# A change to a kernel

A Trainium2 kernel in Tile for eight cores. Each change is traced through the code before it is run; then its result is given, and at the end why.

## The inputs

From the reference program:

~~~python
kernel_name = 'mk_sandwich_d1_jaxref_r4_20619d'
~~~

The reference program's inputs, by name, type and shape, before any split over the cores:

~~~text
L0_attn_hidden_states: bfloat16 [2, 2048, 256]
L0_attn_wq: bfloat16 [256, 1024]
L0_attn_wk: bfloat16 [256, 1024]
L0_attn_wv: bfloat16 [256, 1024]
L0_attn_wo: bfloat16 [1024, 256]
L0_attn_rel_bias: bfloat16 [32, 16]
L0_ffn_gate_w: bfloat16 [8, 256]
L0_ffn_gate_b: bfloat16 [8]
L0_ffn_expert_w: bfloat16 [8, 256, 256]
L0_ffn_expert_b: bfloat16 [8, 256]
~~~

## The kernel

This version passes the check below.

~~~python
import math
import numpy as np
from concourse import bass, mybir
from concourse.kernels.custom_comms.mesh import (
    tile_mesh_allgather_device,
    tile_mesh_alltoall_device,
)
from concourse.masks import make_identity
F32 = mybir.dt.float32
F16 = mybir.dt.float16
BF16 = mybir.dt.bfloat16
I32 = mybir.dt.int32
U32 = mybir.dt.uint32
ACT = mybir.ActivationFunctionType
ALU = mybir.AluOpType
GROUPS = [list(range(8))]
EPS = 1e-5
def input_shard_spec():
    return {}
def _bucket(rel):
    nb = 16
    out = np.where(rel > 0, nb, 0)
    rp = np.abs(rel)
    safe = np.maximum(rp, 1).astype(np.float32)
    large = 8 + (
        np.log(safe / np.float32(8)) / np.float32(math.log(16.0)) * np.float32(8)
    ).astype(np.int32)
    large = np.minimum(large, 15)
    return out + np.where(rp < 8, rp, large)
def _onehot():
    rel = 255 - np.arange(512)
    m = np.zeros((32, 513), np.float32)
    m[_bucket(rel), np.arange(512)] = 1.0
    m[31, 512] = 1.0
    m[15, :] -= 1.0
    return m
def kernel(tc, ins, outs):
    nc = tc.nc
    x = ins["L0_attn_hidden_states"]
    wq, wk, wv, wo = (ins["L0_attn_" + n] for n in ("wq", "wk", "wv", "wo"))
    relb = ins["L0_attn_rel_bias"]
    gate_w, gate_b = ins["L0_ffn_gate_w"], ins["L0_ffn_gate_b"]
    ew, eb = ins["L0_ffn_expert_w"], ins["L0_ffn_expert_b"]
    out = outs[0]
    x_flat = x.rearrange("b s d -> (b s) d")
    out_flat = out.rearrange("b s d -> (b s) d")
    onehot = nc.inline_tensor(_onehot().astype(mybir.dt.np(BF16)), name="onehot_c")
    scratch = nc.dram_tensor("bias_scratch", [2, 512], BF16)
    pid = nc.sync.partition_id()
    from contextlib import ExitStack
    with ExitStack() as st:
        const = st.enter_context(tc.tile_pool(name="const", bufs=1))
        work = st.enter_context(tc.tile_pool(name="work", bufs=2))
        ptp = st.enter_context(tc.tile_pool(name="ptp", bufs=16))
        PS = bass.MemoryType.PSUM
        ps_acc = st.enter_context(tc.tile_pool(name="ps_acc", bufs=1, space=PS))
        ps_m = st.enter_context(tc.tile_pool(name="ps_m", bufs=2, space=PS))
        scores_pool = ExitStack()
        ps_s = scores_pool.enter_context(tc.tile_pool(name="ps_s", bufs=2, space=PS))
        ET = mybir.EngineType
        st.enter_context(
            tc.manual_schedule(engines={ET.PE, ET.Activation, ET.DVE, ET.SP, ET.Pool})
        )
        x_own = const.tile([128, 4, 256], BF16, name="x_own")
        def load_own(s):
            nc.sync.dma_start(
                out=x_own[:, s, :], in_=x_flat[bass.ds(pid * 128 + s * 1024, 128), :]
            )
        w_s = {}
        def load_w(n, w):
            t = const.tile([128, 2, 128], BF16, name="w_" + n)
            nc.sync.dma_start(
                out=t[:],
                in_=w[:, bass.ds(pid * 128, 128)].rearrange("(k p) f -> p k f", p=128),
            )
            w_s[n] = t
        load_own(0)
        load_own(1)
        rb = const.tile([32, 2], BF16, name="rb")
        nc.sync.dma_start(out=rb[:], in_=relb[:, bass.ds(pid * 2, 2)])
        load_w("k", wk)
        load_w("q", wq)
        load_w("v", wv)
        load_own(2)
        load_own(3)
        oh = const.tile([32, 513], BF16, name="oh")
        nc.scalar.dma_start(out=oh[:], in_=onehot[:, :])
        wz = const.tile([128, 512], BF16, name="wz")
        nc.vector.memset(wz[:], 0.0)
        eps_t = const.tile([128, 1], F32, name="eps_t")
        nc.vector.memset(eps_t[:], EPS)
        ident = const.tile([128, 128], F16, name="ident")
        make_identity(nc, ident[:])
        jflip = const.tile([128, 128], BF16, name="jflip")
        nc.gpsimd.memset(jflip[:], 0.0)
        nc.gpsimd.affine_select(
            out=jflip[:], in_=jflip[:], compare_op=ALU.not_equal, fill=1.0,
            base=-127, pattern=[[1, 128]], channel_multiplier=1,
        )
        identb = const.tile([128, 128], BF16, name="identb")
        nc.vector.tensor_copy(identb[:], ident[:])
        ones_f = const.tile([128, 1], F32, name="ones_f")
        nc.vector.memset(ones_f[:], 1.0)
        ones_h = const.tile([128, 1], F16, name="ones_h")
        nc.vector.memset(ones_h[:], 1.0)
        eb_s = const.tile([128, 8 * 256], BF16, name="eb_s")
        row0 = const.tile([128, 128], BF16, name="row0")
        wo_s = const.tile([128, 8, 256], BF16, name="wo_s")
        ew_s = const.tile([128, 8, 2, 256], BF16, name="ew_s")
        gw_s = const.tile([8, 256], BF16, name="gw_s")
        gb_s = const.tile([128, 8], BF16, name="gb_s")
        def late_loads():
            nc.sync.dma_start(out=wo_s[:], in_=wo.rearrange("(r p) d -> p r d", p=128))
            nc.sync.dma_start(
                out=ew_s[:], in_=ew.rearrange("e (h p) d -> p e h d", p=128)
            )
            nc.sync.dma_start(out=gw_s[:], in_=gate_w[:, :])
            nc.sync.dma_start(out=gb_s[:], in_=gate_b[None, :].to_broadcast([128, 8]))
            nc.gpsimd.memset(eb_s[:], 0.0)
            nc.sync.dma_start(
                out=eb_s[0:1, :], in_=eb.rearrange("e o -> (e o)")[None, :]
            )
            nc.gpsimd.memset(row0[:], 0.0)
            nc.gpsimd.memset(row0[0:1, :], 1.0)
        def rsqrt_act(dst, var):
            sd = work.tile([128, 1], F32, name="rs_sd")
            nc.scalar.activation(sd[:], var, ACT.Sqrt, bias=eps_t[:])
            nc.vector.reciprocal(dst, sd[:])
        def rsqrt_seed(dst, var, eps=EPS):
            v = work.tile([128, 1], F32, name="rs_v")
            h = work.tile([128, 1], F32, name="rs_h")
            nc.vector.tensor_scalar(v[:], var, eps, None, ALU.add)
            nc.vector.tensor_scalar(
                dst.bitcast(I32), v[:].bitcast(I32), -0.5, float(0x5F3759DF), ALU.mult, ALU.add
            )
            nc.vector.tensor_scalar(h[:], v[:], -0.5, None, ALU.mult)
            return h
        def rsqrt_newton(dst, h):
            t = work.tile([128, 1], F32, name="rs_t")
            for _ in range(3):
                nc.vector.scalar_tensor_tensor(
                    t[:], dst, h[:, 0:1], dst, ALU.mult, ALU.mult
                )
                nc.vector.scalar_tensor_tensor(dst, t[:], 1.5, dst, ALU.add, ALU.mult)
                yield
        def ln_stats(src, tag):
            stt = work.tile([128, 6], F32, name="l_st" + tag)
            mv = work.tile([128, 2], F32, name="l_mv" + tag)
            rs = work.tile([128, 1], F32, name="l_rs" + tag)
            nc.vector.bn_stats(stt[:], src)
            nc.vector.bn_aggr(mv[:], stt[:])
            return mv, rs
        def ln_apply(dst, src, mv, rs):
            nc.vector.tensor_scalar(
                dst, src, mv[:, 0:1], rs[:], ALU.subtract, ALU.mult
            )
        c_far = const.tile([128, 2], F32, name="c_far")
        et = const.tile([128, 2, 384], BF16, name="et")
        hk = const.tile([128, 2, 384], BF16, name="hk")
        def bias_table_a():
            pb = ps_acc.tile([128, 512], F32, name="acc0")
            nc.tensor.matmul(pb[0:2, :], rb[:], oh[:, 0:512], start=True, stop=True)
            eb2 = const.tile([2, 512], BF16, name="eb2")
            nc.scalar.activation(eb2[:], pb[0:2, :], ACT.Exp)
            nc.sync.dma_start(out=scratch[:, :], in_=eb2[:])
            for h in range(2):
                base = scratch[h, 0:384]
                ap = bass.AP(tensor=base.tensor, offset=base.offset, ap=[[1, 128], [1, 384]])
                nc.sync.dma_start(out=hk[:, h, :], in_=ap)
            pc = ps_m.tile([128, 256], F32, name="misc")
            for h in range(2):
                nc.tensor.matmul(
                    pc[:, h : h + 1], rb[:, h : h + 1].to_broadcast([32, 128]),
                    oh[:, 512:513], start=True, stop=True,
                )
            nc.scalar.activation(c_far[:], pc[:, 0:2], ACT.Exp)
        def bias_table_b():
            for h in range(2):
                pf = ps_acc.tile([128, 512], F32, name=f"acc{h}")
                nc.tensor.matmul(pf[:, 0:384], jflip[:], hk[:, h, :], start=True, stop=True)
                nc.vector.tensor_copy(et[:, h, :], pf[:, 0:384])
        xs = [const.tile([128, 2, 128], F16, name=f"xs{s}") for s in range(4)]
        xall = [const.tile([128, 8, 256], F16, name=f"xall{s}") for s in range(4)]
        stats = {}
        def tok_stats(s):
            stats[s] = ln_stats(x_own[:, s, :], f"x{s}")
        def tok_rs(s):
            mv, rs = stats[s]
            rsqrt_act(rs[:], mv[:, 1:2])
        xns = {}
        def tok_norm(s):
            mv, rs = stats[s]
            xns[s] = work.tile([128, 256], F16, name="p_xn")
            ln_apply(xns[s][:], x_own[:, s, :], mv, rs)
        def tok_send(s):
            pt = ps_m.tile([128, 2, 128], F16, name="misc")
            for k in range(2):
                nc.tensor.transpose(
                    pt[:, k, :], xns[s][:, k * 128 : (k + 1) * 128], ident[:]
                )
            nc.vector.tensor_copy(xs[s][:], pt[:])
            tile_mesh_allgather_device(
                tc, xall[s][:], xs[s][:].rearrange("p k t -> p (k t)"),
                "R P F -> S P R F", replica_groups=GROUPS,
            )
        def tok_background(s):
            tok_stats(s)
            yield
            mv, rs = stats[s]
            h = rsqrt_seed(rs[:], mv[:, 1:2])
            yield
            yield from rsqrt_newton(rs[:], h)
            tok_norm(s)
            yield
            yield
            yield from take()
            tok_send(s)
        def warm(n, dst=None):
            if dst is None:
                dst = ps_s.tile([128, 2, 512], F32, name="S")[:, 0, :]
            for _ in range(n):
                nc.tensor.matmul(dst, wz[:, 0:128], wz[:], start=True, stop=True)
        KT, QT, VL, VR = {}, {}, {}, {}
        for b in range(2):
            KT[b] = const.tile([128, 2048], F16, name=f"kt_{b}")
            QT[b] = const.tile([128, 2048], F16, name=f"qt_{b}")
            VL[b] = const.tile([128, 16, 2, 65], BF16, name=f"vl_{b}")
            VR[b] = const.tile([128, 16, 2, 65], BF16, name=f"vr_{b}")
            nc.gpsimd.memset(VL[b][:, :, :, 64:65], 1.0)
        def xslice(s, j):
            return xall[s][:, 2 * j : 2 * j + 2, :].rearrange(
                "p r (k t) -> p r k t", k=2
            )
        later = []
        room = [True]
        def take():
            while not room[0]:
                yield
            room[0] = False
        def proj(n, s, j, eng=None):
            b, o = s // 2, (s % 2) * 1024 + j * 256
            dst = (KT if n == "k" else QT)[b][:, o : o + 256]
            pp = ps_m.tile([128, 256], F32, name="misc")
            for k in range(2):
                nc.tensor.matmul(
                    pp[:], w_s[n][:, k, :], xslice(s, j)[:, :, k, :],
                    start=k == 0, stop=k == 1,
                )
            if eng is nc.scalar:
                nc.scalar.copy(dst, pp[:])
            else:
                later.append(lambda: nc.vector.tensor_copy(dst, pp[:]))
        def proj_v(s, j):
            b, t0 = s // 2, (s % 2) * 8 + j * 2
            pv = ps_m.tile([128, 2, 128], F32, name="misc")
            for t in range(2):
                for k in range(2):
                    nc.tensor.matmul(
                        pv[:, t, :], xslice(s, j)[:, t, k, :], w_s["v"][:, k, :],
                        start=k == 0, stop=k == 1,
                    )
            def evac():
                nc.vector.tensor_copy(
                    VL[b][:, t0 : t0 + 2, :, 0:64],
                    pv[:].rearrange("p t (h d) -> p t h d", h=2),
                )
                for h in range(2):
                    nc.gpsimd.tensor_scalar(
                        VR[b][:, t0 : t0 + 2, h, :], VL[b][:, t0 : t0 + 2, h, :],
                        c_far[:, h : h + 1], 0.0, ALU.mult, ALU.add,
                    )
            later.append(evac)
        def flush():
            while later:
                later.pop(0)()
        rall = const.tile([128, 64], F32, name="rall")
        sends = [const.tile([128, 8, 128], BF16, name=f"send{s}") for s in range(4)]
        recvs = [const.tile([128, 8, 128], BF16, name=f"recv{s}") for s in range(4)]
        def scores(b, qc, kp):
            s = ps_s.tile([128, 2, 512], F32, name="S")
            for j in range(2):
                kt = kp * 2 + j
                for h in range(2):
                    r = slice(h * 64, h * 64 + 64)
                    nc.tensor.matmul(
                        s[:, h, j * 256 : (j + 1) * 256],
                        KT[b][r, kt * 128 : (kt + 1) * 128],
                        QT[b][r, qc * 256 : (qc + 1) * 256],
                        start=True, stop=True,
                    )
            return s
        def expo(s):
            p = ptp.tile([128, 2, 512], BF16, name="P")
            nc.scalar.activation(p[:], s[:], ACT.Exp)
            return p
        def band(qc, kp, p):
            for j in range(2):
                kt = kp * 2 + j
                blocks = [q for q in (2 * qc, 2 * qc + 1) if abs(q - kt) <= 1]
                if blocks:
                    lo = j * 256 + (blocks[0] - 2 * qc) * 128
                    w = 128 * len(blocks)
                    c0 = (blocks[0] - kt) * 128 + 128
                    nc.vector.tensor_tensor(
                        p[:, :, lo : lo + w], p[:, :, lo : lo + w], et[:, :, c0 : c0 + w],
                        ALU.mult,
                    )
        def av(b, qc, kp, p, accs, first, last):
            for j in range(2):
                kt = kp * 2 + j
                for h in range(2):
                    for qb in range(2):
                        V = VR if kt - (2 * qc + qb) >= 2 else VL
                        c = (h * 2 + qb) * 65
                        for half in range(2):
                            r = slice(half * 64, half * 64 + 64)
                            if len(accs) == 1:
                                r = slice(0, 128)
                                if half:
                                    continue
                            nc.tensor.matmul(
                                accs[half][:, c : c + 65],
                                p[r, h, j * 256 + qb * 128 : j * 256 + (qb + 1) * 128],
                                V[b][r, kt, h, :],
                                start=first and j == 0 and h == 0 and qb == 0,
                                stop=last and j == 1,
                                skip_group_check=True,
                            )
        def finish(b, qc, accs):
            if len(accs) == 1:
                sm = accs[0][:, 0:260].rearrange("p (h q d) -> p h q d", h=2, q=2)
            else:
                tmp = work.tile([128, 260], F32, name="f_tmp")
                nc.vector.tensor_copy(tmp[:], accs[0][:, 0:260])
                sm = work.tile([128, 2, 2, 65], F32, name="f_sum")
                nc.vector.tensor_tensor(
                    sm[:].rearrange("p h q d -> p (h q d)"), tmp[:], accs[1][:, 0:260], ALU.add
                )
                yield
            i = (b * 8 + qc) * 4
            r = rall[:, i : i + 4]
            nc.vector.reciprocal(r, sm[:, :, :, 64].rearrange("p h q -> p (h q)"))
            o = work.tile([128, 2, 2, 64], BF16, name="f_o")
            nc.vector.tensor_tensor(
                o[:].rearrange("p q h d -> p h q d"),
                sm[:, :, :, 0:64],
                r.rearrange("p (h q) -> p h q", h=2)[:, :, :, None].to_broadcast([128, 2, 2, 64]),
                ALU.mult,
            )
            yield
            yield
            yield from take()
            s = b * 2 + qc // 4
            pt = ps_m.tile([128, 256], BF16, name="misc")
            for qb in range(2):
                nc.tensor.transpose(
                    pt[:, qb * 128 : (qb + 1) * 128],
                    o[:, qb].rearrange("p h d -> p (h d)"),
                    identb[:],
                )
            if b * 8 + qc < 15:
                yield
            q8 = (qc % 4) * 2
            nc.vector.tensor_copy(
                sends[s][:, q8 : q8 + 2, :].rearrange("p r t -> p (r t)"), pt[:]
            )
            if qc % 4 == 3:
                tile_mesh_alltoall_device(
                    tc, recvs[s][:], sends[s][:], replica_groups=GROUPS
                )
        x1 = const.tile([128, 4, 256], F32, name="x1")
        x2T = const.tile([128, 4, 2, 128], F16, name="x2T")
        psums = const.tile([128, 4, 2], F32, name="psums")
        pall = [const.tile([128, 8, 2], F32, name=f"pall{b}") for b in range(2)]
        pmine = [const.tile([128, 2], F32, name=f"pmine{b}") for b in range(2)]
        def out_proj(s):
            po = ps_m.tile([128, 256], F32, name="misc")
            for r in range(8):
                nc.tensor.matmul(
                    po[:], recvs[s][:, r, :], wo_s[:, r, :], start=r == 0, stop=r == 7
                )
            return po
        def pool_tokens(s, xn):
            bank = ps_m.tile([128, 512], F16, name="misc")
            pt = bank[:, 0:256].rearrange("p (k t) -> p k t", k=2)
            pq = bank[:, 256:260].bitcast(F32)
            for k in range(2):
                nc.tensor.matmul(
                    pq[:, k : k + 1], xn[:, k * 128 : (k + 1) * 128], ones_h[:],
                    start=True, stop=True,
                )
            for k in range(2):
                nc.tensor.transpose(pt[:, k, :], xn[:, k * 128 : (k + 1) * 128], ident[:])
            return pq, pt
        def pool_share(s, pq, pt):
            b = s // 2
            if s % 2 == 0:
                nc.vector.tensor_copy(psums[:, s, :], pq)
            else:
                nc.vector.tensor_tensor(pmine[b][:], pq, psums[:, s - 1, :], ALU.add)
                tile_mesh_allgather_device(
                    tc, pall[b][:], pmine[b][:], "R P F -> S P R F", replica_groups=GROUPS
                )
            nc.vector.tensor_copy(x2T[:, s, :, :], pt)
        def residual(s, po, rs):
            nc.vector.scalar_tensor_tensor(
                x1[:, s, :], po[:], rs[:, 0:1], x_own[:, s, :], ALU.mult, ALU.add
            )
        def shift(s, mv, rs):
            c = work.tile([128, 1], F32, name="po_c")
            nc.vector.tensor_tensor(c[:], mv[:, 0:1], rs[:], ALU.mult)
            nc.vector.tensor_scalar(
                x1[:, s, :], x1[:, s, :], c[:, 0:1], None, ALU.subtract
            )
        def post(s):
            def rsq(mv, rs):
                h = rsqrt_seed(rs[:], mv[:, 1:2])
                yield
                yield from rsqrt_newton(rs[:], h)
            yield from take()
            pp = out_proj(s)
            yield
            po = work.tile([128, 256], F32, name="po_s")
            nc.vector.tensor_copy(po[:], pp[:])
            yield
            mva, rsa = ln_stats(po[:], "a")
            yield
            yield from rsq(mva, rsa)
            residual(s, po, rsa)
            yield
            mv, rs = ln_stats(x1[:, s, :], "b")
            yield
            yield from rsq(mv, rs)
            xn = work.tile([128, 256], F16, name="po_xn")
            ln_apply(xn[:], x1[:, s, :], mv, rs)
            yield
            yield
            yield from take()
            pq, pt = pool_tokens(s, xn)
            yield
            pool_share(s, pq, pt)
            yield
            shift(s, mva, rsa)
        ewT = const.tile([128, 2, 8 * 256], BF16, name="ewT")
        gwT = const.tile([128, 2, 8], F32, name="gwT")
        gbz = const.tile([128, 8], F32, name="gbz")
        def expert_prep(e):
            pt = ps_m.tile([128, 2, 256], BF16, name="misc")
            for k in range(2):
                for h in range(2):
                    nc.tensor.transpose(
                        pt[:, k, h * 128 : (h + 1) * 128],
                        ew_s[:, e, h, k * 128 : (k + 1) * 128],
                        identb[:],
                    )
            later.append(
                lambda: nc.vector.tensor_copy(ewT[:, :, e * 256 : (e + 1) * 256], pt[:])
            )
        def gate_prep():
            pt = ps_m.tile([128, 2, 8], BF16, name="misc")
            for k in range(2):
                nc.tensor.transpose(
                    pt[:, k, :], gw_s[:, k * 128 : (k + 1) * 128], identb[0:8, 0:8]
                )
            def evac():
                nc.vector.tensor_scalar(gwT[:], pt[:], 1.0 / 2048, None, ALU.mult)
                nc.vector.memset(gbz[:], 0.0)
                nc.vector.tensor_copy(gbz[0:1, :], gb_s[0:1, :])
            later.append(evac)
        idxs, dgap = {}, {}
        def gate_sums(b):
            ps = work.tile([128, 2], F32, name="g_ps")
            nc.vector.tensor_reduce(
                ps[:], pall[b][:].rearrange("p r k -> p k r"), mybir.AxisListType.X, ALU.add
            )
            return ps
        def gate_mm(ps):
            pg = ps_m.tile([128, 2, 8], F32, name="misc")
            nc.tensor.matmul(pg[0:1, 0, :], ones_f[:], gbz[:], start=True, stop=False)
            for k in range(2):
                nc.tensor.matmul(
                    pg[0:1, 0, :], ps[:, k : k + 1], gwT[:, k, :], start=False, stop=k == 1
                )
            for k in range(2):
                nc.tensor.matmul(
                    pg[:, 1, :], ps[:, k : k + 1].to_broadcast([128, 128]), gwT[:, k, :],
                    start=k == 0, stop=k == 1,
                )
            return pg
        def gate_top(b, pg):
            top1 = work.tile([1, 8], F32, name="g_top1")
            idx = const.tile([1, 8], U32, name=f"g_idx{b}")
            nc.vector.max(top1[:], pg[0:1, 0, :])
            nc.vector.max_index(idx[:], top1[:], pg[0:1, 0, :])
            idxs[b] = idx
            lg = work.tile([128, 8], F32, name="g_lg")
            nc.vector.tensor_tensor(lg[:], pg[:, 1, :], gb_s[:], ALU.add)
            top = const.tile([128, 8], F32, name=f"g_top{b}")
            nc.vector.max(top[:], lg[:])
            d = const.tile([128, 1], F32, name=f"g_d{b}")
            nc.vector.tensor_tensor(d[:], top[:, 0:1], top[:, 1:2], ALU.subtract)
            dgap[b] = d
        nratio, epsg = {}, {}
        def gate_values(b):
            th = work.tile([128, 1], F32, name="g_th")
            nc.scalar.activation(th[:], dgap[b][:], ACT.Tanh, scale=0.5)
            yield
            yield
            g = work.tile([128, 1], F32, name="g_g")
            nc.vector.tensor_scalar(g[:], th[:], 1.0, None, ALU.add)
            rg = work.tile([128, 1], F32, name="g_rg")
            nc.vector.reciprocal(rg[:], g[:])
            nratio[b] = const.tile([128, 1], F32, name=f"g_ratio{b}")
            epsg[b] = const.tile([128, 1], F32, name=f"g_eps{b}")
            nc.vector.scalar_tensor_tensor(
                nratio[b][:], th[:], -1.0, rg[:], ALU.add, ALU.mult
            )
            nc.vector.scalar_tensor_tensor(
                epsg[b][:], rg[:], 4 * EPS, rg[:], ALU.mult, ALU.mult
            )
        fin = [const.tile([128, 2, 256], BF16, name=f"fin{b}") for b in range(2)]
        fall = [const.tile([128, 8, 512], BF16, name="fall0")]
        fall += [const.tile([128, 8, 256], BF16, name=f"fall{s}") for s in (2, 3)]
        def load_experts(engines, b):
            return nc.values_load_multi_w_load_instructions(
                idxs[b][0:1, 0:2], engines=engines, min_val=0, max_val=7
            )[1]
        def expert_mm(dst, s, sl):
            for k in range(2):
                nc.tensor.matmul(
                    dst, x2T[:, s, k, :], ewT[:, k, sl], start=k == 0, stop=False
                )
            nc.tensor.matmul(dst, row0[:], eb_s[:, sl], start=False, stop=True)
        hid = const.tile([128, 2, 2, 256], F32, name="hid")
        def hidden0():
            es = load_experts([ET.PE], 0)
            for s in range(2):
                for j in range(2):
                    yield from take()
                    ph = ps_m.tile([128, 256], F32, name="misc")
                    expert_mm(ph[:], s, bass.ds(es[j] * 256, 256))
                    yield
                    nc.vector.tensor_copy(hid[:, s, j, :], ph[:])
                    yield
        dummy = const.tile([128, 1], F32, name="dummy")
        def preload(func):
            nc.scalar.activation(dummy[:], ones_f[:], func)
        ge0 = const.tile([128, 2, 2, 256], F32, name="ge0")
        ge2 = const.tile([128, 8, 256], F32, name="ge2")
        ge3 = const.tile([128, 2, 256], F32, name="ge3")
        y = const.tile([128, 4, 256], F32, name="y")
        ymv = const.tile([128, 4, 2], F32, name="ymv")
        yrs = const.tile([128, 4], F32, name="yrs")
        def mix(s, ga, gb):
            nc.vector.scalar_tensor_tensor(
                y[:, s, :], gb, nratio[s // 2][:, 0:1], ga, ALU.mult, ALU.subtract
            )
        def mix_stats(s):
            stt = work.tile([128, 6], F32, name="y_st")
            nc.vector.bn_stats(stt[:], y[:, s, :])
            nc.vector.bn_aggr(ymv[:, s, :], stt[:])
        def out_row(s, eng):
            b = s // 2
            if eng is nc.gpsimd:
                nb = work.tile([128, 1], F32, name="y_nb")
                eng.tensor_tensor(nb[:], ymv[:, s, 0:1], yrs[:, s : s + 1], ALU.mult)
                eng.tensor_scalar(nb[:], nb[:], -1.0, 0.0, ALU.mult, ALU.add)
                eng.tensor_scalar(
                    y[:, s, :], y[:, s, :], yrs[:, s : s + 1], nb[:], ALU.mult, ALU.add
                )
            else:
                eng.tensor_scalar(
                    y[:, s, :], y[:, s, :], ymv[:, s, 0:1], yrs[:, s : s + 1],
                    ALU.subtract, ALU.mult,
                )
            eng.tensor_tensor(fin[b][:, s % 2, :], x1[:, s, :], y[:, s, :], ALU.subtract)
        def store(s, src):
            nc.sync.dma_start(
                out=out_flat[s * 1024 : (s + 1) * 1024, :].rearrange(
                    "(r p) d -> p r d", p=128
                ),
                in_=src,
            )
        warm(8)
        tok_stats(0)
        tok_rs(0)
        tok_norm(0)
        tok_stats(1)
        tok_send(0)
        warm(3)
        tok_rs(1)
        tok_norm(1)
        tok_send(1)
        bias_table_a()
        proj("k", 0, 0, nc.scalar)
        proj("q", 0, 0)
        flush()
        proj("k", 0, 1, nc.scalar)
        before = {
            0: [("k", 0, 2)], 1: [("k", 0, 3)], 2: [("q", 0, 1)],
            5: [("k", 1, 0)], 6: [("k", 1, 1)], 7: [("k", 1, 2)], 8: [("k", 1, 3)],
        }
        after = {}
        def put(i, f):
            after.setdefault(i, []).append(f)
        for i, j in enumerate((1, 2, 3, 4)):
            put(j, lambda i=i: proj_v(0, i))
        for j in range(4):
            put(8 + j, lambda j=j: proj_v(1, j))
        put(17, gate_prep)
        for n, i in enumerate((13, 20, 25, 32, 40, 48)):
            put(i, lambda n=n: proj("q", (n + 2) // 4, (n + 2) % 4))
        proj_list = [lambda: proj("q", 2, 0)]
        for s in (2, 3):
            for j in range(4):
                proj_list.append(lambda s=s, j=j: proj("k", s, j))
                proj_list.append(lambda s=s, j=j: proj_v(s, j))
        for n, f in enumerate(proj_list):
            put(27 + 2 * n, f)
        for n in range(7):
            put(67 + 7 * n, lambda n=n: proj("q", 2 + (n + 1) // 4, (n + 1) % 4))
        for e in range(8):
            put(62 + 2 * e, lambda e=e: expert_prep(e))
        order = [(0, q, k) for h in range(2) for q in range(2) for k in range(4 * h, 4 * h + 4)]
        order += [(0, q, k) for q in range(2, 8) for k in range(8)]
        order += [(1, q, k) for q in range(7) for k in range(8)]
        order += [(1, 7, k) for k in range(7, -1, -1)]
        av_order = [(0, q, k) for q in range(2) for k in range(8)] + order[16:]
        where = {o: i for i, o in enumerate(order)}
        P = {}
        bg, bands, fill, new = [], [], [], []
        na = 0
        hold = 7
        accs = None
        def chunk_done(b, qc, accs):
            yield from finish(b, qc, accs)
            s = b * 2 + qc // 4
            if qc % 4 == 3 and s < 3:
                for _ in range(8):
                    yield
                yield from post(s)
                if s == 1:
                    for _ in range(8):
                        yield
                    ps = gate_sums(0)
                    yield
                    yield
                    yield from take()
                    pg = gate_mm(ps)
                    yield
                    gate_top(0, pg)
                    yield
                    yield
                    yield from gate_values(0)
                    yield
                    yield from hidden0()
        def do_av():
            nonlocal na, accs
            b, qc, kp = av_order[na]
            if na % 8 == 0:
                accs = [ps_acc.tile([128, 512], F32, name=f"acc{na // 8 % 2}")]
            av(b, qc, kp, P.pop((b, qc, kp)), accs, na % 8 == 0, na % 8 == 7)
            na += 1
            return chunk_done(b, qc, accs) if na % 8 == 0 else None
        N = len(order)
        S = {0: scores(*order[0])}
        for i in range(N):
            if new:
                next(new[0])
                bg = new + bg
                new = []
            if i < 14:
                flush()
                for _ in range(2 if i >= 4 else 0):
                    if bands:
                        band(*bands.pop(0))
            while i >= 14 and bands:
                band(*bands.pop(0))
            flush()
            room[0] = True
            for a in before.get(i, ()):
                proj(*a)
                room[0] = False
            if i + 1 < N:
                S[i + 1] = scores(*order[i + 1])
            if i >= hold:
                for _ in range(2):
                    if na < N and where[av_order[na]] <= i - (2 if i >= 24 else 5):
                        g = do_av()
                        if _ and i >= 26:
                            room[0] = False
                        if g:
                            new.append(g)
                            break
            b, qc, kp = order[i]
            P[order[i]] = p = expo(S.pop(i))
            bands.append((qc, kp, p))
            bg = [g for g in bg if next(g, StopIteration) is not StopIteration]
            fill += after.get(i, ())
            while fill and (room[0] or i < 13):
                room[0] = False
                fill.pop(0)()
            if i == 3:
                bias_table_b()
            if i == 12:
                late_loads()
            if i == 14:
                bg.append(tok_background(2))
            if i == 19:
                bg.append(tok_background(3))
        for g in bg:
            for _ in g:
                pass
        while bands:
            band(*bands.pop(0))
        while na < N:
            g = do_av()
        def experts_mm(h, s, es, e0=0):
            for e in es:
                expert_mm(h[:, e - e0, :], s, slice(e * 256, (e + 1) * 256))
        preload(ACT.Gelu)
        for s in range(2):
            nc.scalar.activation(ge0[:, s], hid[:, s], ACT.Gelu)
        for i in range(2):
            h2 = ps_s.tile([128, 2, 512], F32, name="S")
            h2 = h2[:].rearrange("p a (e o) -> p (a e) o", o=256)
            experts_mm(h2, 2, range(4 * i, 4 * i + 4), 4 * i)
            for j in (0, 2):
                nc.scalar.activation(
                    ge2[:, 4 * i + j : 4 * i + j + 2, :], h2[:, j : j + 2, :], ACT.Gelu
                )
            if i == 0:
                for _ in g:
                    pass
        preload(ACT.Sqrt)
        scores_pool.close()
        ps_t = st.enter_context(tc.tile_pool(name="ps_t", bufs=1, space=PS))
        h3 = ps_t.tile([128, 8, 256], F32, name="h")
        for s in range(2):
            mix(s, ge0[:, s, 0, :], ge0[:, s, 1, :])
        for s in range(2):
            mix_stats(s)
        ysd = work.tile([128, 2], F32, name="y_sd")
        nc.scalar.activation(ysd[:], ymv[:, 0:2, 1], ACT.Sqrt, bias=epsg[0][:])
        po = out_proj(3)
        warm(14, ps_acc.tile([128, 512], F32, name="acc0")[:])
        mva, rsa = ln_stats(po[:], "a")
        rsqrt_act(rsa[:], mva[:, 1:2])
        residual(3, po, rsa)
        nc.vector.reciprocal(yrs[:, 0:2], ysd[:])
        mv, rs = ln_stats(x1[:, 3, :], "b")
        rsqrt_act(rs[:], mv[:, 1:2])
        preload(ACT.Gelu)
        xn = work.tile([128, 256], F16, name="po_xn")
        ln_apply(xn[:], x1[:, 3, :], mv, rs)
        out_row(0, nc.gpsimd)
        pool_share(3, *pool_tokens(3, xn))
        out_row(1, nc.vector)
        tile_mesh_allgather_device(
            tc, fall[0][:], fin[0][:].rearrange("p i d -> p (i d)"), "R P F -> S P R F",
            replica_groups=GROUPS,
        )
        for s in range(2):
            store(s, fall[0][:, :, s * 256 : (s + 1) * 256])
        experts_mm(h3, 3, range(2))
        pg = gate_mm(gate_sums(1))
        experts_mm(h3, 3, range(2, 8))
        gate_top(1, pg)
        es = load_experts([ET.Activation, ET.DVE], 1)
        for _ in gate_values(1):
            pass
        h3f = h3[:].rearrange("p e o -> p (e o)")
        ge2f = ge2[:].rearrange("p e o -> p (e o)")
        for j in range(2):
            nc.scalar.activation(
                ge3[:, j, :], h3f[:, bass.ds(es[j] * 256, 256)], ACT.Gelu
            )
        preload(ACT.Sqrt)
        mix(2, ge2f[:, bass.ds(es[0] * 256, 256)], ge2f[:, bass.ds(es[1] * 256, 256)])
        mix_stats(2)
        mix(3, ge3[:, 0, :], ge3[:, 1, :])
        mix_stats(3)
        shift(3, mva, rsa)
        ysd = work.tile([128, 2], F32, name="y_sd")
        nc.scalar.activation(ysd[:], ymv[:, 2:4, 1], ACT.Sqrt, bias=epsg[1][:])
        nc.vector.reciprocal(yrs[:, 2:4], ysd[:])
        out_row(2, nc.vector)
        out_row(3, nc.vector)
        outs_t = [fall[1][:], fall[2][:]]
        with tc.collective(replica_groups=GROUPS, shared_outs=outs_t, sems=2) as cc:
            incs = [
                cc.remote_dma_broadcast_einops(
                    outs_t[i], fin[1][:, i, :], remote_sem=cc.sems[i],
                    repeat="R P F -> S P R F",
                )
                for i in range(2)
            ]
            for i in range(2):
                cc.wait_inc(cc.sems[i], incs[i], acquire=[outs_t[i]])
        for i in range(2):
            store(2 + i, fall[1 + i][:])
~~~

## The check

Each version is built for the chip and then run in the instruction-level simulator with its race detector on. The run must end, and the outputs must be finite and agree with the reference within bounds. A version can fail by a data race, a semaphore race, a deadlock, NaN or inf, wrong values, a read of memory that it has not written, or a refusal by the build. The simulator fills memory that was never written with NaN and refuses most reads of bytes that still belong to an earlier tile. Tile gives a tile its slot at its first write; tiles of one tag take their slots in the order in which the code first writes them, while other ready work may be reordered; a deadlock over slots is found when the kernel is built.

## Change 1, to the kernel above

~~~diff
--- before.py
+++ after.py
@@ -227,8 +227,8 @@
             VL[b] = const.tile([128, 16, 2, 65], BF16, name=f"vl_{b}")
             VR[b] = const.tile([128, 16, 2, 65], BF16, name=f"vr_{b}")
             nc.gpsimd.memset(VL[b][:, :, :, 64:65], 1.0)
-        def xslice(s, j):
-            return xall[s][:, 2 * j : 2 * j + 2, :].rearrange(
+        def xslice(s, t0, nt):
+            return xall[s][:, t0 : t0 + nt, :].rearrange(
                 "p r (k t) -> p r k t", k=2
             )
         later = []
@@ -237,36 +237,36 @@
             while not room[0]:
                 yield
             room[0] = False
-        def proj(n, s, j, eng=None):
-            b, o = s // 2, (s % 2) * 1024 + j * 256
-            dst = (KT if n == "k" else QT)[b][:, o : o + 256]
-            pp = ps_m.tile([128, 256], F32, name="misc")
+        def proj(n, s, t0, eng=None, nt=2):
+            b, o = s // 2, (s % 2) * 1024 + t0 * 128
+            dst = (KT if n == "k" else QT)[b][:, o : o + nt * 128]
+            pp = ps_m.tile([128, 256], F32, name="misc")[:, 0 : nt * 128]
             for k in range(2):
                 nc.tensor.matmul(
-                    pp[:], w_s[n][:, k, :], xslice(s, j)[:, :, k, :],
+                    pp, w_s[n][:, k, :], xslice(s, t0, nt)[:, :, k, :],
                     start=k == 0, stop=k == 1,
                 )
             if eng is nc.scalar:
-                nc.scalar.copy(dst, pp[:])
+                nc.scalar.copy(dst, pp)
             else:
-                later.append(lambda: nc.vector.tensor_copy(dst, pp[:]))
-        def proj_v(s, j):
-            b, t0 = s // 2, (s % 2) * 8 + j * 2
+                later.append(lambda: nc.vector.tensor_copy(dst, pp))
+        def proj_v(s, x0, nt=2):
+            b, t0 = s // 2, (s % 2) * 8 + x0
             pv = ps_m.tile([128, 2, 128], F32, name="misc")
-            for t in range(2):
+            for t in range(nt):
                 for k in range(2):
                     nc.tensor.matmul(
-                        pv[:, t, :], xslice(s, j)[:, t, k, :], w_s["v"][:, k, :],
+                        pv[:, t, :], xslice(s, x0, nt)[:, t, k, :], w_s["v"][:, k, :],
                         start=k == 0, stop=k == 1,
                     )
             def evac():
                 nc.vector.tensor_copy(
-                    VL[b][:, t0 : t0 + 2, :, 0:64],
-                    pv[:].rearrange("p t (h d) -> p t h d", h=2),
+                    VL[b][:, t0 : t0 + nt, :, 0:64],
+                    pv[:, 0:nt, :].rearrange("p t (h d) -> p t h d", h=2),
                 )
                 for h in range(2):
                     nc.gpsimd.tensor_scalar(
-                        VR[b][:, t0 : t0 + 2, h, :], VL[b][:, t0 : t0 + 2, h, :],
+                        VR[b][:, t0 : t0 + nt, h, :], VL[b][:, t0 : t0 + nt, h, :],
                         c_far[:, h : h + 1], 0.0, ALU.mult, ALU.add,
                     )
             later.append(evac)
@@ -373,13 +373,11 @@
         psums = const.tile([128, 4, 2], F32, name="psums")
         pall = [const.tile([128, 8, 2], F32, name=f"pall{b}") for b in range(2)]
         pmine = [const.tile([128, 2], F32, name=f"pmine{b}") for b in range(2)]
-        def out_proj(s):
-            po = ps_m.tile([128, 256], F32, name="misc")
-            for r in range(8):
+        def out_proj(s, po, r0, r1):
+            for r in range(r0, r1):
                 nc.tensor.matmul(
                     po[:], recvs[s][:, r, :], wo_s[:, r, :], start=r == 0, stop=r == 7
                 )
-            return po
         def pool_tokens(s, xn):
             bank = ps_m.tile([128, 512], F16, name="misc")
             pt = bank[:, 0:256].rearrange("p (k t) -> p k t", k=2)
@@ -418,8 +416,10 @@
                 yield
                 yield from rsqrt_newton(rs[:], h)
             yield from take()
-            pp = out_proj(s)
-            yield
+            pp = ps_m.tile([128, 256], F32, name="misc")
+            for r in range(8):
+                out_proj(s, pp, r, r + 1)
+                yield
             po = work.tile([128, 256], F32, name="po_s")
             nc.vector.tensor_copy(po[:], pp[:])
             yield
@@ -444,17 +444,16 @@
         ewT = const.tile([128, 2, 8 * 256], BF16, name="ewT")
         gwT = const.tile([128, 2, 8], F32, name="gwT")
         gbz = const.tile([128, 8], F32, name="gbz")
-        def expert_prep(e):
-            pt = ps_m.tile([128, 2, 256], BF16, name="misc")
-            for k in range(2):
-                for h in range(2):
-                    nc.tensor.transpose(
-                        pt[:, k, h * 128 : (h + 1) * 128],
-                        ew_s[:, e, h, k * 128 : (k + 1) * 128],
-                        identb[:],
-                    )
+        def expert_prep(e, k):
+            pt = ps_m.tile([128, 256], BF16, name="misc")
+            for h in range(2):
+                nc.tensor.transpose(
+                    pt[:, h * 128 : (h + 1) * 128],
+                    ew_s[:, e, h, k * 128 : (k + 1) * 128],
+                    identb[:],
+                )
             later.append(
-                lambda: nc.vector.tensor_copy(ewT[:, :, e * 256 : (e + 1) * 256], pt[:])
+                lambda: nc.vector.tensor_copy(ewT[:, k, e * 256 : (e + 1) * 256], pt[:])
             )
         def gate_prep():
             pt = ps_m.tile([128, 2, 8], BF16, name="misc")
@@ -519,29 +518,33 @@
                 epsg[b][:], rg[:], 4 * EPS, rg[:], ALU.mult, ALU.mult
             )
         fin = [const.tile([128, 2, 256], BF16, name=f"fin{b}") for b in range(2)]
-        fall = [const.tile([128, 8, 512], BF16, name="fall0")]
-        fall += [const.tile([128, 8, 256], BF16, name=f"fall{s}") for s in (2, 3)]
+        fall = [const.tile([128, 8, 256], BF16, name=f"fall{s}") for s in range(4)]
+        def gather(s):
+            tile_mesh_allgather_device(
+                tc, fall[s][:], fin[s // 2][:, s % 2, :], "R P F -> S P R F",
+                replica_groups=GROUPS,
+            )
         def load_experts(engines, b):
             return nc.values_load_multi_w_load_instructions(
                 idxs[b][0:1, 0:2], engines=engines, min_val=0, max_val=7
             )[1]
         def expert_mm(dst, s, sl):
+            nc.tensor.matmul(dst, row0[:], eb_s[:, sl], start=True, stop=False)
             for k in range(2):
                 nc.tensor.matmul(
-                    dst, x2T[:, s, k, :], ewT[:, k, sl], start=k == 0, stop=False
-                )
-            nc.tensor.matmul(dst, row0[:], eb_s[:, sl], start=False, stop=True)
+                    dst, x2T[:, s, k, :], ewT[:, k, sl], start=False, stop=k == 1
+                )
         hid = const.tile([128, 2, 2, 256], F32, name="hid")
         def hidden0():
             es = load_experts([ET.PE], 0)
             for s in range(2):
                 for j in range(2):
-                    yield from take()
-                    ph = ps_m.tile([128, 256], F32, name="misc")
-                    expert_mm(ph[:], s, bass.ds(es[j] * 256, 256))
-                    yield
-                    nc.vector.tensor_copy(hid[:, s, j, :], ph[:])
-                    yield
+                    for c in (0, 128):
+                        yield from take()
+                        ph = ps_m.tile([128, 128], F32, name="misc")
+                        expert_mm(ph[:], s, bass.ds(es[j] * 256 + c, 128))
+                        yield
+                        nc.vector.tensor_copy(hid[:, s, j, c : c + 128], ph[:])
         dummy = const.tile([128, 1], F32, name="dummy")
         def preload(func):
             nc.scalar.activation(dummy[:], ones_f[:], func)
@@ -595,32 +598,35 @@
         proj("k", 0, 0, nc.scalar)
         proj("q", 0, 0)
         flush()
-        proj("k", 0, 1, nc.scalar)
+        proj("k", 0, 2, nc.scalar)
         before = {
-            0: [("k", 0, 2)], 1: [("k", 0, 3)], 2: [("q", 0, 1)],
-            5: [("k", 1, 0)], 6: [("k", 1, 1)], 7: [("k", 1, 2)], 8: [("k", 1, 3)],
+            0: [("k", 0, 4)], 1: [("k", 0, 6)], 2: [("q", 0, 2)],
+            3: [("k", 1, 0)], 4: [("k", 1, 2)], 6: [("k", 1, 4)], 8: [("k", 1, 6)],
         }
         after = {}
         def put(i, f):
             after.setdefault(i, []).append(f)
-        for i, j in enumerate((1, 2, 3, 4)):
-            put(j, lambda i=i: proj_v(0, i))
+        for i, j in enumerate((2, 4, 5, 6)):
+            put(j, lambda i=i: proj_v(0, 2 * i))
         for j in range(4):
-            put(8 + j, lambda j=j: proj_v(1, j))
-        put(17, gate_prep)
-        for n, i in enumerate((13, 20, 25, 32, 40, 48)):
-            put(i, lambda n=n: proj("q", (n + 2) // 4, (n + 2) % 4))
-        proj_list = [lambda: proj("q", 2, 0)]
-        for s in (2, 3):
-            for j in range(4):
-                proj_list.append(lambda s=s, j=j: proj("k", s, j))
-                proj_list.append(lambda s=s, j=j: proj_v(s, j))
+            put(9 + j, lambda j=j: proj_v(1, 2 * j))
+        put(15, gate_prep)
+        for n, i in enumerate((13, 20, 28, 36, 44, 52)):
+            t = 4 + 2 * n
+            put(i, lambda t=t: proj("q", t // 8, t % 8))
+        proj_list = []
+        for t in range(16):
+            proj_list.append(lambda t=t: proj("k", 2 + t // 8, t % 8, nt=1))
+            proj_list.append(lambda t=t: proj_v(2 + t // 8, t % 8, nt=1))
+            if t < 2:
+                proj_list.append(lambda t=t: proj("q", 2, t, nt=1))
         for n, f in enumerate(proj_list):
-            put(27 + 2 * n, f)
-        for n in range(7):
-            put(67 + 7 * n, lambda n=n: proj("q", 2 + (n + 1) // 4, (n + 1) % 4))
+            put(25 + n, f)
+        for t in range(2, 16):
+            put(64 + 3 * t, lambda t=t: proj("q", 2 + t // 8, t % 8, nt=1))
         for e in range(8):
-            put(62 + 2 * e, lambda e=e: expert_prep(e))
+            for k in range(2):
+                put(65 + 2 * e + k, lambda e=e, k=k: expert_prep(e, k))
         order = [(0, q, k) for h in range(2) for q in range(2) for k in range(4 * h, 4 * h + 4)]
         order += [(0, q, k) for q in range(2, 8) for k in range(8)]
         order += [(1, q, k) for q in range(7) for k in range(8)]
@@ -709,29 +715,44 @@
             if i == 19:
                 bg.append(tok_background(3))
         for g in bg:
+            room[0] = True
             for _ in g:
-                pass
+                flush()
+                room[0] = True
+        for f in fill:
+            f()
+            flush()
         while bands:
             band(*bands.pop(0))
-        while na < N:
-            g = do_av()
-        def experts_mm(h, s, es, e0=0):
-            for e in es:
-                expert_mm(h[:, e - e0, :], s, slice(e * 256, (e + 1) * 256))
+        def experts_mm(tile, s, e):
+            sl = slice(e * 256, (e + 2) * 256)
+            nc.tensor.matmul(tile, row0[:], eb_s[:, sl], start=True, stop=False)
+            experts_add(tile, s, e)
+        def experts_add(tile, s, e):
+            for k in range(2):
+                nc.tensor.matmul(
+                    tile, x2T[:, s, k, :], ewT[:, k, e * 256 : (e + 2) * 256],
+                    start=False, stop=k == 1,
+                )
+        while na < N - 1:
+            do_av()
+        h2 = ps_s.tile([128, 2, 512], F32, name="S")
+        experts_mm(h2[:, 0, :], 2, 0)
+        experts_mm(h2[:, 1, :], 2, 2)
+        g = do_av()
         preload(ACT.Gelu)
         for s in range(2):
             nc.scalar.activation(ge0[:, s], hid[:, s], ACT.Gelu)
-        for i in range(2):
-            h2 = ps_s.tile([128, 2, 512], F32, name="S")
-            h2 = h2[:].rearrange("p a (e o) -> p (a e) o", o=256)
-            experts_mm(h2, 2, range(4 * i, 4 * i + 4), 4 * i)
-            for j in (0, 2):
-                nc.scalar.activation(
-                    ge2[:, 4 * i + j : 4 * i + j + 2, :], h2[:, j : j + 2, :], ACT.Gelu
-                )
-            if i == 0:
-                for _ in g:
-                    pass
+        ge2f = ge2[:].rearrange("p e o -> p (e o)")
+        for j in range(2):
+            nc.scalar.activation(ge2f[:, 512 * j : 512 * (j + 1)], h2[:, j, :], ACT.Gelu)
+        next(g)
+        h2a = ps_acc.tile([128, 512], F32, name="acc0")
+        experts_mm(h2a[:], 2, 4)
+        for _ in g:
+            pass
+        h2b = ps_acc.tile([128, 512], F32, name="acc1")
+        experts_mm(h2b[:], 2, 6)
         preload(ACT.Sqrt)
         scores_pool.close()
         ps_t = st.enter_context(tc.tile_pool(name="ps_t", bufs=1, space=PS))
@@ -742,35 +763,39 @@
             mix_stats(s)
         ysd = work.tile([128, 2], F32, name="y_sd")
         nc.scalar.activation(ysd[:], ymv[:, 0:2, 1], ACT.Sqrt, bias=epsg[0][:])
-        po = out_proj(3)
-        warm(14, ps_acc.tile([128, 512], F32, name="acc0")[:])
+        po = ps_m.tile([128, 256], F32, name="misc")
+        out_proj(3, po, 0, 8)
+        warm(9, ps_m.tile([128, 512], F32, name="misc")[:])
+        h3f = h3[:].rearrange("p e o -> p (e o)")
+        for e in range(0, 8, 2):
+            sl = slice(e * 256, (e + 2) * 256)
+            nc.tensor.matmul(h3f[:, sl], row0[:], eb_s[:, sl], start=True, stop=False)
+        nc.vector.reciprocal(yrs[:, 0:2], ysd[:])
+        out_row(0, nc.gpsimd)
+        gather(0)
         mva, rsa = ln_stats(po[:], "a")
         rsqrt_act(rsa[:], mva[:, 1:2])
         residual(3, po, rsa)
-        nc.vector.reciprocal(yrs[:, 0:2], ysd[:])
         mv, rs = ln_stats(x1[:, 3, :], "b")
         rsqrt_act(rs[:], mv[:, 1:2])
         preload(ACT.Gelu)
+        nc.scalar.activation(ge2f[:, 1024:1536], h2a[:], ACT.Gelu)
+        nc.scalar.activation(ge2f[:, 1536:2048], h2b[:], ACT.Gelu)
         xn = work.tile([128, 256], F16, name="po_xn")
         ln_apply(xn[:], x1[:, 3, :], mv, rs)
-        out_row(0, nc.gpsimd)
         pool_share(3, *pool_tokens(3, xn))
         out_row(1, nc.vector)
-        tile_mesh_allgather_device(
-            tc, fall[0][:], fin[0][:].rearrange("p i d -> p (i d)"), "R P F -> S P R F",
-            replica_groups=GROUPS,
-        )
+        gather(1)
         for s in range(2):
-            store(s, fall[0][:, :, s * 256 : (s + 1) * 256])
-        experts_mm(h3, 3, range(2))
+            store(s, fall[s][:])
+        experts_add(h3f[:, 0:512], 3, 0)
         pg = gate_mm(gate_sums(1))
-        experts_mm(h3, 3, range(2, 8))
+        for e in (2, 4, 6):
+            experts_add(h3f[:, e * 256 : (e + 2) * 256], 3, e)
         gate_top(1, pg)
         es = load_experts([ET.Activation, ET.DVE], 1)
         for _ in gate_values(1):
             pass
-        h3f = h3[:].rearrange("p e o -> p (e o)")
-        ge2f = ge2[:].rearrange("p e o -> p (e o)")
         for j in range(2):
             nc.scalar.activation(
                 ge3[:, j, :], h3f[:, bass.ds(es[j] * 256, 256)], ACT.Gelu
@@ -779,14 +804,15 @@
         mix(2, ge2f[:, bass.ds(es[0] * 256, 256)], ge2f[:, bass.ds(es[1] * 256, 256)])
         mix_stats(2)
         mix(3, ge3[:, 0, :], ge3[:, 1, :])
-        mix_stats(3)
-        shift(3, mva, rsa)
-        ysd = work.tile([128, 2], F32, name="y_sd")
-        nc.scalar.activation(ysd[:], ymv[:, 2:4, 1], ACT.Sqrt, bias=epsg[1][:])
-        nc.vector.reciprocal(yrs[:, 2:4], ysd[:])
-        out_row(2, nc.vector)
-        out_row(3, nc.vector)
-        outs_t = [fall[1][:], fall[2][:]]
+        for s in (2, 3):
+            if s == 3:
+                mix_stats(3)
+                shift(3, mva, rsa)
+            ysd = work.tile([128, 1], F32, name="y_sd1")
+            nc.scalar.activation(ysd[:], ymv[:, s, 1:2], ACT.Sqrt, bias=epsg[1][:])
+            nc.vector.reciprocal(yrs[:, s : s + 1], ysd[:])
+            out_row(s, nc.vector)
+        outs_t = [fall[2][:], fall[3][:]]
         with tc.collective(replica_groups=GROUPS, shared_outs=outs_t, sems=2) as cc:
             incs = [
                 cc.remote_dma_broadcast_einops(
@@ -798,4 +824,4 @@
             for i in range(2):
                 cc.wait_inc(cc.sems[i], incs[i], acquire=[outs_t[i]])
         for i in range(2):
-            store(2 + i, fall[1 + i][:])
+            store(2 + i, fall[2 + i][:])
~~~

### Trace

1. Hunks in order.
   - `xslice`, `proj` and `proj_v` now take a token-tile start and a count `nt`. They touch `xall`, KT, QT, VL, VR and tag "misc" (ps_m, 2 slots).
   - `out_proj` takes its tile and a range. `post` holds one "misc" tile over eight yields.
   - `expert_prep` is split over k.
   - `fall` becomes four tiles, with `gather(s)`.
   - `expert_mm` puts the bias row first. `hidden0` works in 128-column halves.
   - The `before`/`after` tables move: q pieces at 13, 20, 28, 36, 44, 52, and 34 projection pieces at 25 to 58, one per trip.
   - The drain after the loop resets `room` and empties `fill`.
   - The tail has h2, h2a and h2b in other banks, early bias matmuls into h3, and separate square roots for s = 2 and 3.

2. Shapes of `proj`. With nt=2, o = (s%2)*1024 + t0*128, and t0=6 gives 768:1024. With nt=1 the width is 128, the moving slice is [128,1,128] and pp is [128,128]. The stationary operand is unchanged. `proj_v` at x0=7, s=3 gives t0=15 and writes VL[:,15:16]. The shapes agree.

3. Early table. Scores for order[8] = (0,0,4) are emitted at trip 7 and need K columns 1024:1280. `("k",1,0)` sits at trip 3 and flushes at trip 4. `("k",1,6)` at trip 8 covers k-tiles 14 and 15, that is kp=7, first used at order[11], emitted at trip 10. It is evacuated by the flush of trip 9. This closes.

4. Does holding `pp` for eight trips starve "misc"? The first `post` starts after chunk (0,3), past trip 40. Evacuations in `later` are flushed before the next trip's allocation, so the other slot frees through a DVE copy that comes earlier in the code. A tile from a generator is copied one step later. `tok_send`, which writes and copies in one step, is finished by then. No cycle is seen.

5. `expert_mm` order. The first matmul over `dst` has start=True and the last stop=True, over the same columns, so the sum is the same. In h3, four start=True matmuls each fill one whole 2 KiB bank (512 fp32). Per the Trainium skill's PSUM page, the start flag clears written-bits over the whole bank for the quadrants written. Each bank has one group, so no later start clears another's bits before `experts_add`.

6. `fill` is a FIFO: `fill += after.get(i, ())`, then `while fill and (room[0] or i < 13)`, with `room[0] = False` before each pop. From trip 13 on, at most one piece is popped per trip, and none if something else took the room. Does each q piece still come before its scores?

7. Deadline for qc=4. `order` has 16 entries for q 0 and 1, then eight per q, so (0,4,0) is order[32]. `S[i + 1] = scores(*order[i + 1])` emits it at i=31, ahead of that trip's `fill` pop. It reads QT[0][:, 1024:1280]. The only writer is n=2, t=8: `proj("q", 1, 0)`, o=1024, now put at 28 (it was 25). It has to be popped by trip 30, since the copy goes through `later` and is flushed at the next trip's start.

8. `do_av` by trips (limit i-5 below 24, then i-2).
   - i=7: na=2. i=8: na=4. Next `where` is 8, so i=13, 14, 15, 16 give na=5, 6, 7, 8.
   - i=17: 10. i=18: 12. i=19: 14. i=20: 16, chunk (0,1) done. i=21, 22, 23: 17, 18, 19.
   - i=24: 21. i=25: 23. i=26: item 23, na=24, chunk (0,2) done, break.
   - i=27: limit 25, items 24 and 25, na=26. The second has `_`=1, so `if _ and i >= 26: room[0] = False`.
   - From i=28 on, one item per trip.

9. Room takers.
   - `finish(0,2)`: trip 27 gives it two steps (`next(new[0])`, then the bg step), which are its two yields. At trip 28 `take()` succeeds, so the room is gone.
   - `tok_background(3)`, appended at the end of trip 19: stats at 20, seed at 21, Newton at 22, 23, 24, norm at 25, yield at 26, `take()` at 27. The room is already False at 27. At 28 `finish`, first in `bg = new + bg`, has it. It takes at 29.
   - So trips 27, 28 and 29 have no pop.

10. `fill` from 25. `proj_list` runs k0, v0, q(2,0), k1, v1, q(2,1), k2 and so on.
    - 25: k0 popped. 26: v0 popped. Nothing older is queued: q t=4 went at 13, `gate_prep` at 15 and q t=6 at 20, all with room.
    - 27: q(2,0) queued, no pop.
    - 28: the q t=8 piece, put first, then k1. Queue: q(2,0), q t=8, k1.
    - 29: v1 added.
    - 30: q(2,1) added, and the one pop is q(2,0).
    - 31: `scores(0,4,0)` is emitted. Only afterwards is q t=8 popped, and its copy comes in the flush of trip 32.

11. Can anything else have written those bytes? QT[0] is a bufs=1 const tile with no memset. The other q pieces for b=0 cover 0:1024 and 1280:2048. So the matmul reads columns 1024:1280 that no earlier instruction writes. Dependencies follow the order of the code, so the later copy is merely held behind this read. The baseline put the piece at 25, where room was free.

12. The same fault returns for qc=5. Its piece is put at 36, and its scores are emitted at i=39. The queue already holds at least four older pieces and grows by one each trip, with at most one pop, so it is popped near 41 or later.

13. Remaining places. `fall[s]` for 0 and 1 are separate gather outputs with a store each. h2a takes "acc0" after chunk (1,6) was read. `next(g)` does the reads of acc1 before h2b is written. The y_sd1 slots rotate with bufs=2. In the drain `room[0] = True` lets every `take()` pass. No fault is met ahead of step 10.

14. Ranking. The QT read of step 10 is fixed by the Python order and occurs on every schedule, on every core. The memory is unwritten and NaN-filled, so a NaN could be what is noticed, but the first event is a read of never-written memory. The forecast is failure by such a read at scores (0,4,0).

Verdict before the run: it reads memory that it has not written, or goes out of bounds (chance of passing: 4 in 100).

### Result

The version read memory that it had not written, or went out of bounds.

~~~text
concourse.bass_interp.WorkerFailure: Worker process crashed during simulation: 1 (exit code 1), 2 (exit code 1), 3 (exit code 1), 4 (exit code 1), 5 (exit code 1), 6 (exit code 1), 7 (exit code 1), 8 (exit code 1)
Worker 1 raised RuntimeError: Attempt to read data for sbuf tensor qt_0_169 (id: 37) accessed memory that's uninitialized
(The other workers' errors are in this exception's `raised`, and on stderr.)
~~~

## Trying a fix

Step 10 finds it: `qt_0` is `QT[0]`, read at trip 31 before its t=8 piece is popped. Step 12's slip recurs in `put(64 + 3 * t, ...)`: t=3 is queued at 73, but scores (1,1,0) come at 71; t=5 at 79 also misses 79's scores.

~~~diff
--- before.py
+++ after.py
@@ -612,5 +612,5 @@
             put(9 + j, lambda j=j: proj_v(1, 2 * j))
         put(15, gate_prep)
-        for n, i in enumerate((13, 20, 28, 36, 44, 52)):
+        for n, i in enumerate((13, 16, 17, 19, 20, 21)):
             t = 4 + 2 * n
             put(i, lambda t=t: proj("q", t // 8, t % 8))
@@ -622,7 +622,7 @@
                 proj_list.append(lambda t=t: proj("q", 2, t, nt=1))
         for n, f in enumerate(proj_list):
-            put(25 + n, f)
+            put(24 + n, f)
         for t in range(2, 16):
-            put(64 + 3 * t, lambda t=t: proj("q", 2 + t // 8, t % 8, nt=1))
+            put(58 + 2 * t, lambda t=t: proj("q", 2 + t // 8, t % 8, nt=1))
         for e in range(8):
             for k in range(2):
~~~

Trips 16, 17, 19, 20 and 21 have room, so batch 0's q pieces precede the backlog. Starting at 24, after `tok_send(2)` at 23, the 34 pieces end at 65. Pieces t=2 and t=3 pop at 68 and 69 against a limit of 70; t=5 and t=7 meet 78 and 86. Expert pieces finish before `hidden0` at 116. The risk is a miscounted room or a hidden fault in the tail, which has not yet run. Chance of passing: 82 in 100.

The patched version passed the check.

The patched version passed, but was not run on a chip. This cures the fault: each q piece's copy now precedes its scores. It gives up the later spacing of batch 0's q pieces and the spacing of three trips in batch 1. No run tested the three changed lines apart, so the need for `58 + 2 * t` rests on the count. By the same count the start at 24 is only a margin of one trip: from 25, t=3 would pop at 70, which is still its limit. No further place to mend shows.

## Why change 1 failed

The deciding rule comes from the code: a q or k piece queued in `fill` must be popped at least two trips before the index in `order` of its first reader, because `later` is flushed only at the next trip's start and the scores are issued one trip ahead. Before the change, the 17 projection pieces from 27 on came every second trip, and the q piece was queued at 25, ahead of them, while room was free.

The same rule governs batch 1, where pieces of one token tile make each chunk wait for two.

A chip would be harmed: the matmul would use whatever those SBUF bytes hold (not run).

The trace in hindsight. The forecast of failure was right. Steps 8 to 10 decided it and hold on a recount. Step 12's second fault is real in the count, though the failing run stopped before it could show: after trip 35 five older pieces remain, so the piece put at 36 leaves no earlier than 41, while its scores are issued at 39. The patched version lacks it, since that piece is popped at 19. The trace did not follow batch 1's q pieces past trip 64, where t=3 and t=5 were queued too late. It also did not replay the backlog to its end: by the count the k piece t=15 of batch 1 pops at 71 against a limit of 69, and the q piece t=2, queued at its limit of 70 behind older pieces, is late too. The patched version mends all of these as well, and no run showed them alone. The failing run settles that the first event is the unwritten read, which step 14 had weighed against NaN, and confirms the tensor. The columns rest on the count.

To carry over. When work pieces are moved in a first-in first-out queue that is drained only as room allows, replay the queue to its end with every room taker. Each piece must be popped in a trip before the one that issues its reader, so that the flush at that trip's start comes ahead of the reader; the trip at which the piece is queued proves at most that it comes too late.
